# Gated cross-attention followed by an expert-routed feed-forward block, batch 64

A Trainium2 kernel in raw Bass, and a series of changes to it. Each change is traced through the code, then its result is given.

The attention phase handles 64 batches in 16 groups of four. One step of index g overlaps the projections of group g, the scores and softmax of group g - 1, the output projection and router of group g - 2, and the loads for group g + 1. Within a step every compute engine walks s = 0 to 15, and a unit of four heads passes through `Exp`, the fp16 split, transposes, values and normalisation at fixed lags (`LE` 0 up to `LD` 6). Operands are split into high and low parts so that matrix products keep more precision, and buffers such as `m_ps`, `x_in` (also viewed as `xlnT`) and `wraw` (also viewed as `mask`) are reused. Every order between engines is set by explicit semaphore counts that rise through the whole phase; later phases gather the rows for each expert, run the experts and combine the results.

## The inputs

The reference program's inputs, by name, type and shape:

~~~text
x: float32 [64, 128, 256]
ctx_1024: float32 [64, 128, 256]
mask_BxSxS2_ff1: float32 [64, 128, 128]
g_xattn: float32 [1]
g_ffn: float32 [1]
L0_xattn_Wq: float32 [256, 256]
L0_xattn_bq: float32 [256]
L0_xattn_Wk: float32 [256, 256]
L0_xattn_bk: float32 [256]
L0_xattn_Wv: float32 [256, 256]
L0_xattn_bv: float32 [256]
L0_xattn_Wo: float32 [256, 256]
L0_xattn_bo: float32 [256]
L0_ffn_gate_w: float32 [8, 256]
L0_ffn_w_gate: float32 [8, 1024, 256]
L0_ffn_w_up: float32 [8, 1024, 256]
L0_ffn_w_down: float32 [8, 256, 1024]
~~~

## The kernel

This version passes the check below. Parts that the changes do not touch are left out, as marked.

~~~python
from contextlib import ExitStack
import concourse.bass as bass
from concourse import mybir
F32 = mybir.dt.float32
F32R = mybir.dt.float32r
F16 = mybir.dt.float16
BF16 = mybir.dt.bfloat16
ALU = mybir.AluOpType
ACT = mybir.ActivationFunctionType
AXX = mybir.AxisListType.X
B, S, D = 64, 128, 256
H, DH = 16, 16
E, FF, K = 8, 1024, 32
P = 128
DC = D // P
FC = FF // P
GB = 4
G = B // GB
T = GB * S
HU = 4
UB = H // HU
U = GB * UB
HC = P // DH
VP = 3 * DH
EPS = 1e-5
RB = P // E
RT = B // RB
EC = P // K
SLOTS = B * K
NT = SLOTS // 512
class Chain:
    def __init__(self, eng, sem, base=0):
        self.eng, self.sem, self.base, self.n = eng, sem, base, 0
    def mark(self, ins):
        self.n += 1
        ins.then_inc(self.sem, 1)
    def settle(self):
        self.eng.wait_ge(self.sem, self.base + self.n)
    def link(self, ins):
        self.mark(ins)
        self.settle()
class Room:
    def __init__(self, nc, ctx, tag):
        self.nc, self.ctx, self.tag = nc, ctx, tag
    def sb(self, name, shape, dt):
        return self.ctx.enter_context(self.nc.sbuf_tensor(f"{self.tag}_{name}", shape, dt))
    def ps(self, name, shape, dt):
        return self.ctx.enter_context(self.nc.psum_tensor(f"{self.tag}_{name}", shape, dt))
    def sem(self, name):
        return self.ctx.enter_context(self.nc.semaphore(f"{self.tag}_{name}"))
def raw(ap):
    return ap.bitcast(F32)
def constants(nc, keep, a):
# ... lines 54 to 63 left out
    with ExitStack() as ctx:
# ... lines 65 to 69 left out
        def _(sp):
            sp.dma_start(g[:, 0:1], a["g_xattn"].partition_broadcast(P)).then_inc(loaded, 16)
            sp.dma_start(g[:, 1:2], a["g_ffn"].partition_broadcast(P)).then_inc(loaded, 16)
        @block.scalar
        def _(act):
            act.wait_ge(loaded, 32)
            nc.scalar.activation(c["tg"][:], g[:], ACT.Tanh).then_inc(pooled, 1)
        @block.gpsimd
        def _(pool):
            chain = Chain(pool, pool_link)
            for name in ("id32", "id16", "idb"):
                chain.mark(nc.gpsimd.memset(c[name][:], 0.0))
            chain.mark(nc.gpsimd.memset(c["own"][:], 1.0))
            chain.mark(nc.gpsimd.iota(c["slot"][:], pattern=[[1, K]], base=0, channel_multiplier=0,
                                      allow_small_or_imprecise_dtypes=True))
            chain.settle()
            for name in ("id32", "id16", "idb"):
                chain.mark(nc.gpsimd.affine_select(out=c[name][:], in_=c[name][:], compare_op=ALU.not_equal, fill=1.0,
                                                   base=0, pattern=[[-1, P]], channel_multiplier=1))
            for half in range(DC):
# ... lines 90 to 95 left out
LE, LH, LO, LT, LP, LD = 0, 2, 2, 4, 5, 6
def attention(nc, c, a, x2_dram, xln_dram):
    with ExitStack() as ctx:
        r = Room(nc, ctx, "a")
        WN = ("q", "k", "v", "o")
# ... lines 101 to 111 left out
        yT = r.sb("yT", [P, DC, T], F32)
        yhi = r.sb("yhi", [P, DC, T], F32R)
        ylo = r.sb("ylo", [P, DC, T], F32R)
        mask = wraw[:].rearrange("p c n -> p (c n)").rearrange("p (b q) -> p b q", b=GB)
        far = r.sb("far", [P, 2, GB, S], F32)
        stats = r.sb("stats", [P, 2, GB, 6], F32)
        mv = r.sb("mv", [P, 2, GB, 2], F32)
        rstd = r.sb("rstd", [P, 2, GB], F32)
        xn = r.sb("xn", [P, GB, D], F32)
        xnhi = r.sb("xnhi", [P, DC, T], F32R)
        xnlo = r.sb("xnlo", [P, DC, T], F32R)
        qhi = r.sb("qhi", [P, 2, DC, T], F32R)
        qlo = r.sb("qlo", [P, 2, DC, T], F32R)
        kk = r.sb("kk", [P, 2, DC, T], F32R)
        kb = [r.sb(f"kb{i}", [P, 2, DC, HC, 2 * S], F32R) for i in range(2)]
        v32 = r.sb("v32", [P, 2, D], F32)
        vr = r.sb("vr", [P, 2, D], F32)
        v3 = r.sb("v3", [P, 2, GB, H, 3, DH], BF16)
        negs = r.sb("negs", [P, 2, HU, S], F32)
        negmax = r.sb("negmax", [P, 2, HU], F32)
        prob = r.sb("prob", [P, 4, HU, S], F32)
        sums = r.sb("sums", [P, GB, H], F32)
        rinv = r.sb("rinv", [P, 2, H], F32)
        phl = r.sb("phl", [P, 4, 2, HU, S], F16)
        pT = r.sb("pT", [P, 2, 2, HU, S], F16)
        osum = r.sb("osum", [P, 2, H // 2, DH], F32)
        on = r.sb("on", [P, 2, GB, D], F32)
        ohi, olo = xnhi, xnlo
        x2 = r.sb("x2", [P, GB, D], F32)
        xln = r.sb("xln", [P, GB, D], F32)
        xlnT = x_in[:].rearrange("p b d -> p (b d)").rearrange("p (c t) -> p c t", c=DC)
        lg = r.sb("lg", [P, GB, E], F32)
        lgx = r.sb("lgx", [P, GB, E], F32)
        lmax = r.sb("lmax", [P, GB], F32)
        lsum = r.sb("lsum", [P, GB], F32)
        score_ps = [r.ps(f"score{i}", [P, HU, S], F32) for i in range(2)]
        pT_ps = [r.ps(f"pT_ps{i}", [P, 2, HU, S], F16) for i in range(2)]
        o_ps = [r.ps(f"o_ps{i}", [P, 512], F32) for i in range(2)]
        m_ps = [r.ps(f"m_ps{i}", [P, 512], F32) for i in range(2)]
        w_loaded, w_split, w_link = r.sem("w_loaded"), r.sem("w_split"), r.sem("w_link")
        w_hi = r.sem("w_hi")
        const_loaded, bias_ready = r.sem("const_loaded"), r.sem("bias_ready")
        kb_zero = r.sem("kb_zero")
        x_loaded, y_loaded, mask_loaded, xres_loaded = (r.sem(n) for n in ("x_loaded", "y_loaded", "mask_loaded", "xres_loaded"))
        y_split, yhi_ready = r.sem("y_split"), r.sem("yhi_ready")
        ln_link, ln2_link, soft_link, on_link = (r.sem(n) for n in ("ln_link", "ln2_link", "soft_link", "on_link"))
        stats_ready, rstd_ready, xn_ready, rstd_link = (r.sem(n) for n in ("stats_ready", "rstd_ready", "xn_ready", "rstd_link"))
        xnT_full, xnhi_ready, xn_split = r.sem("xnT_full"), r.sem("xnhi_ready"), r.sem("xn_split")
        q_full, qhi_ready, q_split = r.sem("q_full"), r.sem("qhi_ready"), r.sem("q_split")
# ... lines 161 to 167 left out
        pT_out = [r.sem("pT_out_even"), r.sem("pT_out_odd")]
        o_read, on_ready = r.sem("o_read"), r.sem("on_ready")
        oT_full, ohi_ready, o_split = r.sem("oT_full"), r.sem("ohi_ready"), r.sem("o_split")
        wo_full, x2_ready, stats2_ready, rstd2_ready, xln_ready = (
# ... lines 172 to 177 left out
        y_v = a["ctxT"].rearrange("(c p) (g t) -> g p c t", p=P, t=T)
        mask_v = a["mask"].rearrange("(g b) q k -> g q b k", b=GB)
        x2_v = x2_dram.rearrange("(g b) p d -> g p b d", b=GB)
        xln_v = xln_dram.rearrange("(g b) p d -> g p b d", b=GB)
# ... lines 182 to 194 left out
        def by_head(t):
            return t[:].rearrange("p b (h d) -> p (b h) d", d=DH)
        def v_parts(par, n):
            return [v3[:, par, 2 * n:2 * n + 2, :, i, :].rearrange("p b h d -> p (b h) d") for i in range(3)]
        def lagging(g, s, lag, has_b, has_c):
            if s >= lag:
                return (s - lag, 1, (g - 1) * U + s - lag) if has_b else None
            return (s - lag + U, 2, (g - 2) * U + s - lag + U) if has_c else None
        def early(n, first):
            return isinstance(n, int) and n < first
        A_XT, A_Q, A_K, A_V = 0, 1, 3, 4
        C_OT, C_WO, C_LNT, C_LG = 8, 9, 14, 15
        C_RSTD = 13
        L_STATS, L_Y, L_XN, A_FAR = 7, 8, 10, 3
        block = ctx.enter_context(nc.Block())
        @block.sync
        def _(sp):
            for n, name in enumerate(WN):
                if n:
                    sp.wait_ge(w_split, n)
                sp.dma_start(wraw[:], a[f"w{name}T"].rearrange("(c p) n -> p c n", p=P)).then_inc(w_loaded, 16)
            sp.dma_start(gateT[:], a["gateT"].rearrange("(c p) n -> p c n", p=P)).then_inc(const_loaded, 16)
            with nc.allow_non_contiguous_dma(reason="bias columns, once"):
                sp.dma_start(bqk[:, 0, :], a["bq"].rearrange("(c p) -> p c", p=P)).then_inc(const_loaded, 16)
                sp.dma_start(bqk[:, 1, :], a["bk"].rearrange("(c p) -> p c", p=P)).then_inc(const_loaded, 16)
            sp.dma_start(bvo[:, 0, :], a["bv"].partition_broadcast(P)).then_inc(const_loaded, 16)
            sp.dma_start(bvo[:, 1, :], a["bo"].partition_broadcast(P)).then_inc(const_loaded, 16)
            def step(g, par, has_a, has_b, has_c, has_l):
                if has_l:
                    if not early(g, 0):
                        if not early(g, 3):
                            sp.wait_ge(lg_full, g - 2)
                        sp.wait_ge(y_split, (g + 1) * 2)
                        sp.wait_ge(xn_ready, g + 1)
                    sp.dma_start(x_in[:], x_v[g + 1]).then_inc(x_loaded, 16)
                    sp.dma_start(yT[:], y_v[g + 1]).then_inc(y_loaded, 16)
                if has_a:
                    if not early(g, 1):
                        sp.wait_ge(far_ready, g)
                    else:
                        sp.wait_ge(w_split, 4)
                    sp.dma_start(mask, mask_v[g]).then_inc(mask_loaded, 16)
                if has_c:
                    if not early(g, 3):
                        sp.wait_ge(x2_ready, (g - 2) * 2)
                    sp.dma_start(x_res[:], x_v[g - 2]).then_inc(xres_loaded, 16)
                for pair in range(2):
                    if has_a:
                        sp.wait_ge(k_split, (g + 1) * 2)
                        if not early(g, 1):
                            sp.wait_ge(score_full, g * U - U // 2 + pair * U // 2)
                        for h in range(HC):
                            for x in range(2):
                                sp.dma_start(raw(kb[pair][h * DH:(h + 1) * DH, x, :, h, :]),
                                             raw(kk[h * DH:(h + 1) * DH, x, :, pair * 2 * S:(pair + 1) * 2 * S])
                                             ).then_inc(k_spread[pair], 16)
                    if has_c and pair == 0:
                        sp.wait_ge(x2_ready, (g - 1) * 2)
                        sp.dma_start(x2_v[g - 2], x2[:]).then_inc(x2_stored, 16)
                if has_c:
                    sp.wait_ge(xln_ready, g - 1)
                    sp.dma_start(xln_v[g - 2], xln[:]).then_inc(xln_stored, 16)
            sp.wait_ge(kb_zero, 2)
# ... lines 258 to 261 left out
        def _(pool):
# ... lines 263 to 272 left out
            def step(g, par, has_a, has_b, has_c, has_l):
                for s in range(U):
                    if at := lagging(g, s, LO, has_b, has_c):
                        v, back, u = at
                        pool.wait_ge(phi_ready, u + 1)
                        nc.gpsimd.tensor_tensor(phl[:, v % 4, 1], prob[:, v % 4], phl[:, v % 4, 0],
                                                ALU.subtract).then_inc(plo_ready, 1)
                    if has_l and s == L_STATS:
                        pool.wait_ge(stats_ready, g + 2)
                        rsqrt(0, stats_ready, rstd_ready, 1 + (g + 2) + (0 if early(g, 2) else g - 2))
                    if has_l and s == L_Y:
                        for h in range(DC):
                            pool.wait_ge(yhi_ready, g + 2)
                            nc.gpsimd.tensor_tensor(ylo[:, h, :], yT[:, h, :], yhi[:, h, :], ALU.subtract).then_inc(y_split, 1)
                    if has_c and s == 2:
                        pool.wait_ge(xres_loaded, (g - 1) * 16)
                        nc.gpsimd.tensor_tensor(x_res[:], x_res[:], bvo[:, 1:2, :].to_broadcast([P, GB, D]),
                                                ALU.add).then_inc(xres_biased, 1)
                    if has_c and s == C_RSTD:
                        pool.wait_ge(stats2_ready, g - 1)
                        norms = G if isinstance(g, int) and g >= G - 1 else g + 2
                        rsqrt(1, stats2_ready, rstd2_ready, 1 + norms + (g - 1))
                    if has_a and s in (A_V + 2, A_V + 4):
                        n = (s - A_V) // 2 - 1
                        v1, v2, v3_ = v_parts(par, n)
                        pool.wait_ge(v1_ready, g * 2 + n + 1)
                        nc.gpsimd.tensor_tensor(by_head(vr), by_head(v32), v1, ALU.subtract).then_inc(vr_ready, 1)
                        pool.wait_ge(v2_ready, g * 2 + n + 1)
                        nc.gpsimd.tensor_tensor(v3_, by_head(vr), v2, ALU.subtract).then_inc(v_ready, 1)
            steps(pool, step)
        @block.tensor
        def _(pe):
            pe.wait_ge(w_split, 4)
            pe.wait_ge(const_loaded, 80)
            def three(out, whi_, wlo_, xhi_, xlo_, first, last):
# ... lines 308 to 310 left out
            def step(g, par, has_a, has_b, has_c, has_l):
                old = 1 - par
                def scores(s):
                    b, m = s // UB, s % UB
                    ch, h0 = m // 2, (m % 2) * HU
                    pair, t = b // 2, slice((b % 2) * S, (b % 2 + 1) * S)
                    u = (g - 1) * U + s
# ... lines 318 to 324 left out
                    q2 = qlo[:, old, ch, b * S:(b + 1) * S]
                    k1 = kb[pair][:, 0, ch, h0:h0 + HU, t]
                    k2 = kb[pair][:, 1, ch, h0:h0 + HU, t]
                    three(score_ps[s % 2][:], q1, q2, k1, k2, True, True).then_inc(score_full, 1)
                def transposes(v, back, u):
                    pe.wait_ge(plo_ready, u + 1)
                    if not early(u, 2):
                        pe.wait_ge(pT_out[v % 2], (g - back) * (U // 2) + v // 2)
                    for part in range(2):
                        for h in range(HU):
                            last = nc.tensor.transpose(pT_ps[v % 2][:, part, h, :], phl[:, v % 4, part, h, :], c["id16"][:])
                    last.then_inc(pT_full, 1)
                def values(v, back, u):
                    b, m = v // UB, v % UB
                    pe.wait_ge(v_ready, (g - back + 1) * 2)
                    pe.wait_ge(pT_out[v % 2], (g - back) * (U // 2) + v // 2 + 1)
                    if m % 2 == 0 and not early(u, UB):
                        pe.wait_ge(o_read, (g - back) * GB * 2 + b * 2 + m // 2 - 1)
                    bank = o_ps[m // 2]
                    for h in range(HU):
                        at = ((m % 2) * HU + h) * VP
                        for part in range(2):
                            last = nc.tensor.matmul(bank[:, at:at + VP], pT[:, v % 2, part, h, :],
                                                    v3[:, old if back == 1 else par, b, m * HU + h, :, :].rearrange("p n d -> p (n d)"),
                                                    start=(part == 0), stop=(part == 1))
                    last.then_inc(pv_done, 1)
                for s in range(U):
# ... lines 352 to 357 left out
                    if has_c and s == C_OT:
                        pe.wait_ge(on_ready, (g - 1) * GB * 2)
                        if has_a:
                            pe.wait_ge(v32_ready, (g + 1) * 2)
                        else:
                            pe.wait_ge(v32_ready, G * 2)
                            pe.wait_ge(lgx_ready, g - 2)
# ... lines 365 to 377 left out
                        if b % 2:
                            last.then_inc(wo_full, 1)
                    if has_c and s == C_LNT:
                        pe.wait_ge(xln_ready, g - 1)
                        for ch in range(DC):
                            for b in range(GB):
                                last = nc.tensor.transpose(m_ps[ch][:, b * S:(b + 1) * S],
                                                           xln[:, b, ch * P:(ch + 1) * P], c["id32"][:])
                            last.then_inc(xlnT_full, 1)
                    if has_c and s == C_LG:
                        pe.wait_ge(xlnT_out, (g - 1) * 2)
                        for b in range(GB):
                            for ch in range(DC):
                                last = nc.tensor.matmul(m_ps[0][:, b * E:(b + 1) * E], xlnT[:, ch, b * S:(b + 1) * S],
                                                        gateT[:, ch, :], start=(ch == 0), stop=(ch == DC - 1))
                        last.then_inc(lg_full, 1)
                    if has_a and s == A_XT:
                        pe.wait_ge(xn_ready, g + 1)
                        if not early(g, 3):
                            pe.wait_ge(lgx_ready, g - 2)
                            pe.wait_ge(xlnT_out, (g - 2) * 2)
                        elif not early(g, 1):
                            pe.wait_ge(v32_ready, g * 2)
                        for ch in range(DC):
                            for b in range(GB):
                                last = nc.tensor.transpose(m_ps[ch][:, b * S:(b + 1) * S],
                                                           xn[:, b, ch * P:(ch + 1) * P], c["id32"][:])
                            last.then_inc(xnT_full, 1)
                    if has_a and s in (A_Q, A_K):
                        name, hi, lo, full = ("q", xnhi, xnlo, q_full) if s == A_Q else ("k", yhi, ylo, k_full)
                        if s == A_Q:
                            pe.wait_ge(xn_split, (g + 1) * 2)
                        else:
                            pe.wait_ge(y_split, (g + 1) * 2)
                            pe.wait_ge(yhi_ready, g + 1)
                            pe.wait_ge(q_split, (g + 1) * 2)
                        for n in range(DC):
                            for ch in range(DC):
                                last = three(m_ps[n][:], whi[name][:, ch, n * P:(n + 1) * P],
                                             wlo[name][:, ch, n * P:(n + 1) * P], hi[:, ch, :], lo[:, ch, :],
                                             ch == 0, ch == DC - 1)
                            last.then_inc(full, 1)
                    if has_a and A_V <= s < A_V + GB:
# ... lines 421 to 423 left out
                        t = slice(b * S, (b + 1) * S)
                        for ch in range(DC):
                            last = three(m_ps[b // 2][:, (b % 2) * D:(b % 2 + 1) * D], yhi[:, ch, t], ylo[:, ch, t],
                                         whi["v"][:, ch, :], wlo["v"][:, ch, :], ch == 0, ch == DC - 1)
                        if b % 2:
                            last.then_inc(v_full, 1)
            steps(pe, step)
        @block.scalar
        def _(act):
            for n, name in enumerate(WN):
                act.wait_ge(w_loaded, 16 * (n + 1))
                nc.scalar.activation(whi[name][:], wraw[:], ACT.Copy, scale=-0.25 if name == "q" else 1.0).then_inc(w_hi, 1)
            act.wait_ge(bias_ready, 1)
            def step(g, par, has_a, has_b, has_c, has_l):
                for s in range(U):
                    if at := lagging(g, s, LE, has_b, has_c):
                        v, back, u = at
                        b, m = v // UB, v % UB
                        act.wait_ge(negs_ready, u + 1)
                        if not early(u, 4):
                            act.wait_ge(plo_ready, u - 3)
                        if m == 0 and not early(u, U):
                            act.wait_ge(on_ready, (g - back - 1) * GB * 2 + (b + 1) * 2)
                        for h in range(HU):
                            last = nc.scalar.activation(prob[:, v % 4, h, :], negs[:, v % 2, h, :], ACT.Exp, scale=-1.0,
                                                        bias=negmax[:, v % 2, h:h + 1],
                                                        accum_out=sums[:, b, m * HU + h:m * HU + h + 1])
                        last.then_inc(prob_ready, 1)
                    if (at := lagging(g, s, LT, has_b, has_c)) and at[0] % 2 == 0:
                        v, back, u = at
                        act.wait_ge(pT_full, u + 1)
                        if not early(u, 2):
                            act.wait_ge(pv_done, u - 1)
                        nc.scalar.activation(pT[:, 0], pT_ps[0][:], ACT.Copy).then_inc(pT_out[0], 1)
                    if has_c and s == C_OT:
                        for ch in range(DC):
                            act.wait_ge(oT_full, (g - 2) * 2 + ch + 1)
                            act.wait_ge(q_full, (g + 1 if has_a else G) * 2)
                            nc.scalar.activation(ohi[:, ch, :], m_ps[ch][:], ACT.Copy).then_inc(ohi_ready, 1)
                    if has_c and s == C_LNT:
                        for ch in range(DC):
                            act.wait_ge(xlnT_full, (g - 2) * 2 + ch + 1)
                            act.wait_ge(xn_ready, g + 2 if has_l else G)
                            nc.scalar.activation(xlnT[:, ch, :], m_ps[ch][:], ACT.Copy).then_inc(xlnT_out, 1)
                    if has_c and s == C_LG:
                        act.wait_ge(lgx_ready, g - 1)
                        nc.scalar.activation(lgx[:], lg[:], ACT.Exp).then_inc(lg_out, 1)
                    if has_a and s == A_XT:
                        for ch in range(DC):
                            act.wait_ge(xnT_full, g * 2 + ch + 1)
                            if not early(g, 3):
                                act.wait_ge(wo_full, (g - 2) * 2)
                            elif not early(g, 1):
                                act.wait_ge(q_full, g * 2)
                            nc.scalar.activation(xnhi[:, ch, :], m_ps[ch][:], ACT.Copy).then_inc(xnhi_ready, 1)
                    if has_a and s == A_Q:
                        for ch in range(DC):
                            act.wait_ge(q_full, g * 2 + ch + 1)
                            if not early(g, 2):
                                act.wait_ge(score_full, (g - 1) * U)
                            nc.scalar.activation(qhi[:, par, ch, :], m_ps[ch][:], ACT.Identity,
# ... lines 485 to 493 left out
                    if has_a and s in (A_V + 2, A_V + 4):
                        n = (s - A_V) // 2 - 1
                        v1, v2, _ = v_parts(par, n)
                        act.wait_ge(v32_ready, g * 2 + n + 1)
                        if not early(g, 2):
                            act.wait_ge(pv_done, (g - 1) * U)
                        nc.scalar.activation(v1, by_head(v32), ACT.Copy).then_inc(v1_ready, 1)
# ... lines 501 to 504 left out
        def _(dve):
            for n, name in enumerate(WN):
                dve.wait_ge(w_hi, n + 1)
                nc.vector.scalar_tensor_tensor(out=wlo[name][:], in0=wraw[:], scalar=-0.25 if name == "q" else 1.0,
                                               in1=whi[name][:], op0=ALU.mult, op1=ALU.subtract).then_inc(w_split, 1)
            dve.wait_ge(const_loaded, 80)
            nc.vector.tensor_scalar(bvo[:, 1, :], bvo[:, 1, :], c["tg"][:, 0:1], None, ALU.mult).then_inc(w_link, 1)
# ... lines 512 to 514 left out
            def norm(x_tile, out, n, chain, ready, rstd_done, count, done):
                for b in range(GB):
                    chain.mark(nc.vector.bn_stats(stats[:, n, b, :], x_tile[:, b, :]))
                chain.settle()
                nc.vector.tensor_copy(after[:, 2 + n:3 + n], stats[:, n, 0, 0:1])
# ... lines 520 to 528 left out
            def step(g, par, has_a, has_b, has_c, has_l):
                old = 1 - par
                for s in range(U):
                    if has_b:
                        u = (g - 1) * U + s
                        b = s // UB
                        dve.wait_ge(score_full, u + 1)
                        if s == 0:
                            dve.wait_ge(far_ready, g)
                        if not early(u, 2):
                            dve.wait_ge(prob_ready, u - 1)
                        nc.vector.tensor_copy(after[:, s % 2:s % 2 + 1], score_ps[s % 2][:, 0, 0:1])
                        for h in range(HU):
                            last = nc.vector.tensor_tensor_reduce(
                                out=negs[:, s % 2, h, :], in0=score_ps[s % 2][:, h, :], in1=far[:, old, b, :], scale=1.0,
                                scalar=3.0e38, op0=ALU.add, op1=ALU.min, accum_out=negmax[:, s % 2, h:h + 1])
                        last.then_inc(negs_ready, 1)
                    if at := lagging(g, s, LH, has_b, has_c):
                        v, back, u = at
                        dve.wait_ge(prob_ready, u + 1)
                        if not early(u, 4):
                            dve.wait_ge(pT_full, u - 3)
                        nc.vector.tensor_copy(phl[:, v % 4, 0], prob[:, v % 4]).then_inc(phi_ready, 1)
                    if (at := lagging(g, s, LT, has_b, has_c)) and at[0] % 2:
                        v, back, u = at
                        dve.wait_ge(pT_full, u + 1)
                        if not early(u, 2):
                            dve.wait_ge(pv_done, u - 1)
                        nc.vector.tensor_copy(pT[:, 1], pT_ps[1][:]).then_inc(pT_out[1], 1)
                    if (at := lagging(g, s, LD, has_b, has_c)) and at[0] % 2:
                        v, back, u = at
                        b, half = v // UB, (v % UB) // 2
                        n = (g - back) * (U // 2) + (v - 1) // 2
                        hs = slice(half * HC, (half + 1) * HC)
                        chain = Chain(dve, on_link, n)
                        chain.mark(nc.vector.reciprocal(rinv[:, b % 2, hs], sums[:, b, hs]))
                        dve.wait_ge(pv_done, u + 1)
                        nc.vector.tensor_reduce(osum[:, half], o_ps[half][:, 0:HC * VP].rearrange("p (h n d) -> p h d n", n=3, d=DH),
                                                AXX, ALU.add).then_inc(o_read, 1)
                        chain.settle()
                        dve.wait_ge(o_read, n + 1)
                        nc.vector.tensor_tensor(
                            on[:, old if back == 1 else par, b, half * P:(half + 1) * P].rearrange("p (h d) -> p h d", d=DH),
                            osum[:, half], rinv[:, b % 2, hs].unsqueeze(2).to_broadcast([P, HC, DH]), ALU.mult).then_inc(on_ready, 1)
                    if has_a and s == A_FAR:
                        dve.wait_ge(mask_loaded, (g + 1) * 16)
                        nc.vector.tensor_scalar(far[:, par], mask, -1.0, -1e9, ALU.add, ALU.mult).then_inc(far_ready, 1)
                    if has_l and s == L_STATS:
                        dve.wait_ge(x_loaded, (g + 2) * 16)
                        norm(x_in, xn, 0, Chain(dve, ln_link, (g + 1) * GB), stats_ready, None, None, None)
                    if has_l and s == L_Y:
                        dve.wait_ge(y_loaded, (g + 2) * 16)
                        if has_a:
                            dve.wait_ge(v_full, (g + 1) * 2)
                        nc.vector.tensor_copy(yhi[:], yT[:]).then_inc(yhi_ready, 1)
                    if has_l and s == L_XN:
                        if has_a:
                            dve.wait_ge(xnT_full, (g + 1) * 2)
                        normalise(x_in, xn, 0, rstd_ready, g + 2, xn_ready)
                    if has_c and s == C_OT:
                        for ch in range(DC):
                            dve.wait_ge(ohi_ready, (g - 2) * 2 + ch + 1)
                            nc.vector.tensor_tensor(olo[:, ch, :], m_ps[ch][:], ohi[:, ch, :], ALU.subtract).then_inc(o_split, 1)
                    if has_c and s in (C_WO + 1, C_WO + 3):
                        n = (s - C_WO) // 2
                        dve.wait_ge(wo_full, (g - 2) * 2 + n + 1)
                        if n == 0:
                            dve.wait_ge(xres_biased, g - 1)
                            if not early(g, 3):
                                dve.wait_ge(x2_stored, (g - 2) * 16)
                        nc.vector.scalar_tensor_tensor(
# ... lines 600 to 609 left out
                    if has_c and s == C_LG:
# ... lines 611 to 617 left out
                        chain.link(nc.vector.tensor_reduce(lsum[:], lgx[:], AXX, ALU.add))
                        chain.link(nc.vector.reciprocal(lmax[:], lsum[:]))
                        chain.link(nc.vector.tensor_tensor(lgx[:], lgx[:], lmax[:].unsqueeze(2).to_broadcast([P, GB, E]), ALU.mult))
                        chain.link(nc.vector.tensor_copy(c["aff"][:, bass.ds((g - 2) * (GB * E), GB * E)],
# ... lines 622 to 636 left out
                    if has_a and s in (A_V + 1, A_V + 3):
                        n = (s - A_V) // 2
                        dve.wait_ge(v_full, g * 2 + n + 1)
                        if not early(g, 1) or n:
                            dve.wait_ge(v_ready, g * 2 + n)
                        nc.vector.tensor_tensor(v32[:], m_ps[n][:].rearrange("p (b d) -> p b d", b=2),
# ... lines 643 to 683 left out
        def later(g):
            return not isinstance(g, int) or g > 1
        @block.sync
        def _(sp):
            def load(g, par):
                sp.dma_start(xg[:, par], xln_v[g]).then_inc(x_loaded[par], 16)
            load(0, 0)
            load(1, 1)
            def step(g, par):
                sp.wait_ge(ghi_ready, (g + 1) * 4)
                sp.wait_ge(glo_ready, (g + 1) * 4)
                for x, t in ((0, ghi), (1, glo)):
                    for ch in range(DC):
                        dst = rows_dram[x, ch, g].rearrange("e p n -> p e n")
                        sp.dma_start(dst, raw(t[:, par, ch]).rearrange("p e b k -> p e (b k)")).then_inc(stored[par], 16)
            def step_and_load(g, par):
                step(g, par)
                load(g + 2, par)
# ... lines 702 to 752 left out
            def step(g, par):
                act.wait_ge(x_loaded[par], (g - par) * 8 + 16)
                if not isinstance(g, int) or g > 0:
                    act.wait_ge(x_full, g * 4)
                nc.scalar.activation(xhi[:], xg[:, par], ACT.Copy).then_inc(xhi_ready, 1)
                act.wait_ge(hot_ready, g + 1)
                if not isinstance(g, int) or g > 0:
                    act.wait_ge(g_full, g)
                nc.scalar.activation(hotb[:], hot[:, par].bitcast(F32), ACT.Copy).then_inc(hotb_ready, 1)
                for ch in range(DC):
                    for n in range(2):
                        act.wait_ge(x_full, g * 4 + ch * 2 + n + 1)
                        if later(g) and ch == 0 and n == 0:
                            act.wait_ge(stored[par], (g - par) * 32)
                        nc.scalar.activation(ghi[:, par, ch, :, 2 * n:2 * n + 2, :].rearrange("p e b k -> p b e k"),
                                             x_ps[ch * 2 + n][:], ACT.Copy).then_inc(ghi_ready, 1)
                act.wait_ge(hT_full, g + 1)
                nc.scalar.activation(c["onehotT"][:, bass.ds(g * GB, GB)], hT_ps[:], ACT.Copy).then_inc(hT_out, 1)
            pairs(act, step)
        @block.gpsimd
        def _(pool):
            def step(g, par):
                pool.wait_ge(xhi_ready, g + 1)
                nc.gpsimd.tensor_tensor(xlo[:], xg[:, par], xhi[:], ALU.subtract).then_inc(xlo_ready, 1)
            pairs(pool, step)
# ... lines 778 to 803 left out
            def step(g, par):
                if later(g):
                    dve.wait_ge(g_full, g - 1)
                nc.vector.tensor_copy(aff_now[:, par], aff3[:, bass.ds(g * GB, GB)]).then_inc(g_link, 1)
                nc.vector.tensor_tensor(hot[:, par].rearrange("p b e k -> p (b e) k"),
                                        pos[:, bass.ds(g * (GB * E), GB * E)].unsqueeze(2).to_broadcast([P, GB * E, K]),
                                        c["slot"][:].unsqueeze(1).to_broadcast([P, GB * E, K]), ALU.is_equal).then_inc(hot_ready, 1)
                for ch in range(DC):
                    for n in range(2):
                        dve.wait_ge(ghi_ready, g * 4 + ch * 2 + n + 1)
                        nc.vector.tensor_tensor(glo[:, par, ch, :, 2 * n:2 * n + 2, :].rearrange("p e b k -> p b e k"),
                                                x_ps[ch * 2 + n][:],
                                                ghi[:, par, ch, :, 2 * n:2 * n + 2, :].rearrange("p e b k -> p b e k"),
                                                ALU.subtract).then_inc(glo_ready, 1)
                dve.wait_ge(g_full, g + 1)
                if not isinstance(g, int) or g > 0:
                    dve.wait_ge(g_out, g)
                nc.vector.tensor_tensor(gsel[:].rearrange("p (b h) n -> p b h n", h=DC),
                                        g_ps[:].rearrange("p (b h) n -> p b h n", h=DC),
                                        c["own"][:].rearrange("p h n e -> p h (n e)").unsqueeze(1).to_broadcast([P, GB, DC, 3 * E]),
                                        ALU.mult).then_inc(g_read, 1)
                dve.wait_ge(g_read, g + 1)
                nc.vector.tensor_reduce(c["gating"][:, bass.ds(g * GB, GB), :].rearrange("p b h -> p (b h)"),
                                        gsel[:], AXX, ALU.add).then_inc(g_out, 1)
            pairs(dve, step)
def experts(nc, c, a, rows_dram, out_dram):
    with ExitStack() as ctx:
        r = Room(nc, ctx, "e")
        WK = ("g", "u", "d")
# ... lines 833 to 857 left out
        NG = T // S
# ... lines 859 to 865 left out
        def later(e, n=0):
            return not isinstance(e, int) or e > n
        @block.sync
        def _(sp):
            def load_weights(e, n):
                k = WK[n]
                if later(e) or n:
                    sp.wait_ge(w_split, e * 3 + n)
                sp.dma_start(stage[:].rearrange("p (c i) -> p c i", c=shape[k][1]), w_view[k][e]).then_inc(w_loaded, 16)
            def chunk_in(e, n):
# ... lines 876 to 910 left out
        def _(pe):
            def expert(e, par):
                hi, lo = whi[par], wlo[par]
                pe.wait_ge(w_split, (e + 1) * 3)
                def down(n, j):
                    t = (e * NT + n) * FC + j
# ... lines 917 to 990 left out
        def _(dve):
            def split_lo(e, par, n):
                k = WK[n]
                dve.wait_ge(w_hi, e * 3 + n + 1)
                nc.vector.tensor_tensor(wlo[par][k][:], stage[:].rearrange("p (c i) -> p c i", c=shape[k][1]), whi[par][k][:],
                                        ALU.subtract).then_inc(w_split, 1)
            def rows_out(e, n):
                for g in range(2):
# ... lines 999 to 1030 left out
def combine(nc, c, a, x2_dram, rows_out_dram, y_dram):
    CB = 2
    with ExitStack() as ctx:
# ... lines 1034 to 1050 left out
        N = B // CB
# ... lines 1052 to 1058 left out
        def later(n, k=0):
            return not isinstance(n, int) or n > k
        @block.sync
        def _(sp):
            def step(n, par):
                if later(n, 1):
                    sp.wait_ge(lo_ready, n - 1)
                    sp.wait_ge(y_ready, n - 1)
                sp.dma_start(rows[:, par], rows_v[n]).then_inc(loaded[par], 16)
                sp.dma_start(xres[:, par], x2_v[n]).then_inc(res_loaded[par], 16)
            pairs(sp, step)
        @block.gpsimd
        def _(pool):
            def step(n, par):
                if later(n, 1):
                    pool.wait_ge(full, n - 1)
                nc.gpsimd.tensor_copy(hot[:, par], c["onehotT"][:, bass.ds(n * CB, CB)]).then_inc(hot_ready, 1)
            pairs(pool, step)
        @block.scalar
        def _(act):
            def step(n, par):
                act.wait_ge(gate_ready, n + 1)
                act.wait_ge(loaded[par], (n - par) * 8 + 16)
                if later(n, 1):
                    act.wait_ge(full, n - 1)
                for b in range(CB):
                    for h in range(DC):
                        last = nc.scalar.activation(rhi[:, par, b, h, :], rows[:, par, b, h, :], ACT.Copy,
                                                    scale=gate[:, par, b, h:h + 1])
                last.then_inc(hi_ready, 1)
                act.wait_ge(y_ready, n + 1)
                act.dma_start(y_v[n], y[:, par]).then_inc(stored[par], 16)
# ... lines 1091 to 1095 left out
            def step(n, par):
                pe.wait_ge(hot_ready, n + 1)
                pe.wait_ge(lo_ready, n + 1)
                if later(n, 1):
                    pe.wait_ge(y_ready, n - 1)
                for b in range(CB):
                    for h in range(DC):
                        for part, x in enumerate((rhi, rlo)):
                            last = nc.tensor.matmul(ps[par][:, b, :], hot[:, par, b, h, :], x[:, par, b, h, :],
                                                    start=(h == 0 and part == 0), stop=(h == DC - 1 and part == 1))
                last.then_inc(full, 1)
# ... lines 1107 to 1109 left out
            def step(n, par):
                if later(n, 1):
                    dve.wait_ge(lo_ready, n - 1)
                    dve.wait_ge(hi_ready, n - 1)
                nc.vector.tensor_copy(gate[:, par], c["gating"][:, bass.ds(n * CB, CB), :]).then_inc(gate_ready, 1)
                dve.wait_ge(hi_ready, n + 1)
                for b in range(CB):
                    for h in range(DC):
                        last = nc.vector.scalar_tensor_tensor(out=rlo[:, par, b, h, :], in0=rows[:, par, b, h, :],
                                                              scalar=gate[:, par, b, h:h + 1], in1=rhi[:, par, b, h, :],
                                                              op0=ALU.mult, op1=ALU.subtract)
                last.then_inc(lo_ready, 1)
                dve.wait_ge(full, n + 1)
                dve.wait_ge(res_loaded[par], (n - par) * 8 + 16)
                if later(n, 1):
                    dve.wait_ge(stored[par], (n - par) * 8)
                nc.vector.scalar_tensor_tensor(out=y[:, par], in0=ps[par][:], scalar=c["tg"][:, 1:2], in1=xres[:, par],
                                               op0=ALU.mult, op1=ALU.add).then_inc(y_ready, 1)
            pairs(dve, step)
def program(nc, a, y_dram):
    x2_dram = nc.dram_tensor("x2_scratch", [B, S, D], F32, kind="Internal").ap()
    xln_dram = nc.dram_tensor("xln_scratch", [B, S, D], F32, kind="Internal").ap()
    rows_in = nc.dram_tensor("rows_in", [2, DC, G, E, P, GB * K], F32, kind="Internal").ap()
    rows_out = nc.dram_tensor("rows_out", [B, E, K, D], F32, kind="Internal").ap()
# ... lines 1134 to 1141 left out
def kernel(x, ctx_1024, mask_BxSxS2_ff1, g_xattn, g_ffn, L0_xattn_Wq, L0_xattn_bq, L0_xattn_Wk, L0_xattn_bk,
# ... lines 1143 to 1156 left out
    aps = {k: nc.dram_tensor(k, v.shape, mybir.dt.from_np(v.dtype), kind="ExternalInput").ap() for k, v in arrays.items()}
    y = nc.dram_tensor("y", (B, S, D), F32, kind="ExternalOutput").ap()
# ... lines 1159 to 1162 left out
~~~

## The check

Each version is built for the chip and then run in the instruction-level simulator with its race detector on. The run must end, and the outputs must be finite and agree with the reference within bounds. A version can fail by a data race (a PSUM bank conflict among them), a semaphore race, a deadlock, NaN or inf, wrong values, a read of memory that it has not written, or a refusal by the build. The simulator fills memory that was never written with NaN and refuses most reads of bytes that still belong to an earlier tile.

## Change 1, to the kernel above

~~~diff
--- before.py
+++ after.py
@@ -130,7 +130,7 @@
         negs = r.sb("negs", [P, 2, HU, S], F32)
         negmax = r.sb("negmax", [P, 2, HU], F32)
         prob = r.sb("prob", [P, 4, HU, S], F32)
-        sums = r.sb("sums", [P, GB, H], F32)
+        sums = r.sb("sums", [P, 2, H], F32)
         rinv = r.sb("rinv", [P, 2, H], F32)
         phl = r.sb("phl", [P, 4, 2, HU, S], F16)
         pT = r.sb("pT", [P, 2, 2, HU, S], F16)
@@ -222,10 +222,10 @@
             def step(g, par, has_a, has_b, has_c, has_l):
                 if has_l:
                     if not early(g, 0):
+                        sp.wait_ge(xn_ready, g + 1)
                         if not early(g, 3):
                             sp.wait_ge(lg_full, g - 2)
                         sp.wait_ge(y_split, (g + 1) * 2)
-                        sp.wait_ge(xn_ready, g + 1)
                     sp.dma_start(x_in[:], x_v[g + 1]).then_inc(x_loaded, 16)
                     sp.dma_start(yT[:], y_v[g + 1]).then_inc(y_loaded, 16)
                 if has_a:
@@ -442,12 +442,12 @@
                         act.wait_ge(negs_ready, u + 1)
                         if not early(u, 4):
                             act.wait_ge(plo_ready, u - 3)
-                        if m == 0 and not early(u, U):
-                            act.wait_ge(on_ready, (g - back - 1) * GB * 2 + (b + 1) * 2)
+                        if m == 0 and not early(u, 2 * UB):
+                            act.wait_ge(on_ready, (g - back) * GB * 2 + (b - 1) * 2)
                         for h in range(HU):
                             last = nc.scalar.activation(prob[:, v % 4, h, :], negs[:, v % 2, h, :], ACT.Exp, scale=-1.0,
                                                         bias=negmax[:, v % 2, h:h + 1],
-                                                        accum_out=sums[:, b, m * HU + h:m * HU + h + 1])
+                                                        accum_out=sums[:, b % 2, m * HU + h:m * HU + h + 1])
                         last.then_inc(prob_ready, 1)
                     if (at := lagging(g, s, LT, has_b, has_c)) and at[0] % 2 == 0:
                         v, back, u = at
@@ -561,7 +561,7 @@
                         n = (g - back) * (U // 2) + (v - 1) // 2
                         hs = slice(half * HC, (half + 1) * HC)
                         chain = Chain(dve, on_link, n)
-                        chain.mark(nc.vector.reciprocal(rinv[:, b % 2, hs], sums[:, b, hs]))
+                        chain.mark(nc.vector.reciprocal(rinv[:, b % 2, hs], sums[:, b % 2, hs]))
                         dve.wait_ge(pv_done, u + 1)
                         nc.vector.tensor_reduce(osum[:, half], o_ps[half][:, 0:HC * VP].rearrange("p (h n d) -> p h d n", n=3, d=DH),
                                                 AXX, ALU.add).then_inc(o_read, 1)
~~~

The change cuts `sums` to two slots indexed by `b % 2`, has the `Exp` wait for an `on_ready` count two batches back, and moves a `xn_ready` wait earlier. Two things are to be checked: whether the new `on_ready` count covers the `reciprocal` that last read the slot, and whether the vector engine reaches that count without needing `ohi_ready` or other marks issued after the waiting `Exp`.

Counted over all groups, the batch of an `Exp` is N = (g - back) * 4 + b, so the new wait asks `on_ready` for 2 * (N - 1): both halves of every batch through N - 2, which last held slot `b % 2`. Each `on_ready` mark follows `chain.settle()`, which waits for the `reciprocal`'s `on_link` mark. The count covers the reader.

The last of those marks comes at lag `LD` = 6, one trip of s after the waiting `Exp`. In step g = 2, b = 0 asks for 8 - 2 = 6, and the sixth mark is v = 11 at s = 1. Behind that `Exp`, at s = 0, stand the scalar engine's seventh `pT_out[0]` mark and its `xnhi_ready` marks.

An `Exp` let through there is held at s = 8, where printed lines close the circle. There b = 2 asks for 8 + 2 = 10, and the tenth mark is v = 3 at s = 9. At s = 8 the vector engine's `C_OT` branch waits for `ohi_ready` >= 1, which the scalar engine issues behind that `Exp`. The scalar engine never leaves step 2.

Verdict: it deadlocks.

Result: the version deadlocked.

~~~text
DeadlockException: Deadlock detected!
simulate(): machine quiescent with 27 timeline(s) still parked — deadlock:
  core 0 I-1595: parked on SemWait { wait: SyncWait { sync_type: semaphore, id: 149, ant_name: Some("a_pT_out_even"), wait_mode: sem_ge_imm, wait_value: Some(7), wait_reg: None }, receive_overhead_ns: 12 }
  core 0 I-206: parked on SemWait { wait: SyncWait { sync_type: semaphore, id: 132, ant_name: Some("a_k_split"), wait_mode: sem_ge_imm, wait_value: Some(6), wait_reg: None }, receive_overhead_ns: 0 }
  core 0 I-5575: parked on DeviceAcquire { device: Engine { engine: Activation, component: WAIT_STAGE }, role: OTHER, parts: DeviceParts { mask: 65535, mode: 0 } }
[cut]
~~~

## Change 2, to the kernel above

~~~diff
--- before.py
+++ after.py
@@ -231,9 +231,7 @@
                 if has_a:
                     if not early(g, 1):
                         sp.wait_ge(far_ready, g)
-                    else:
-                        sp.wait_ge(w_split, 4)
-                    sp.dma_start(mask, mask_v[g]).then_inc(mask_loaded, 16)
+                    sp.dma_start(mask[:], mask_v[g]).then_inc(mask_loaded, 16)
                 if has_c:
                     if not early(g, 3):
                         sp.wait_ge(x2_ready, (g - 2) * 2)
~~~

The change drops the sync engine's `w_split` wait before the first load of `mask`, which is a view of `wraw`, and writes the destination as `mask[:]`. Two things are to be checked: whether the remaining waits order that load after the last read of `wraw` by the weight split, and whether `mask[:]` names the same bytes and shape as `mask`.

For each weight the scalar engine copies `wraw` into `whi`, and the vector engine's `scalar_tensor_tensor` then reads `wraw` after `w_hi` >= n + 1. The fourth split is the last reader. In step g = 0 the sync engine, before loading `x_v[1]`, waits for `y_split` >= 2. Pool gives those two marks in the preceding step, after `yhi_ready` >= 1. That mark is on `nc.vector.tensor_copy(yhi[:], yT[:])`, which the vector engine issues after all four splits, the `bvo` scaling and the first `norm`. The Trainium skill's PSUM page says that this queue is strict FIFO and that an engine-attached increment fires on completion, so `y_split` = 2 places the `mask` load after the fourth split. From g = 1 on, `far_ready` >= g orders each load after the previous read of `mask`.

`mask` is already an access pattern: `wraw` viewed as 128 partitions by 512 elements, then as `[128, 4, 128]`. A full slice on the first index keeps offset, steps and counts, so `mask[:]` matches `mask_v[g]`, shaped q, b, k, exactly as `mask` does.

Verdict: it passes the check.

Result: the version passed the check.

## Change 3, to the kernel above

~~~diff
--- before.py
+++ after.py
@@ -447,7 +447,7 @@
                         for h in range(HU):
                             last = nc.scalar.activation(prob[:, v % 4, h, :], negs[:, v % 2, h, :], ACT.Exp, scale=-1.0,
                                                         bias=negmax[:, v % 2, h:h + 1],
-                                                        accum_out=sums[:, b, m * HU + h:m * HU + h + 1])
+                                                        accum_out=sums[:, b % 2, m * HU + h:m * HU + h + 1])
                         last.then_inc(prob_ready, 1)
                     if (at := lagging(g, s, LT, has_b, has_c)) and at[0] % 2 == 0:
                         v, back, u = at
~~~

The change makes the `Exp` accumulate its row sums into `sums[:, b % 2, ...]`, while the shape of `sums` and the `reciprocal` that reads it stay as they are. Two things are to be checked: whether every `sums[:, b, hs]` that the `reciprocal` reads has been written for that batch, and whether the `on_ready` wait keeps each written row intact until its reader is done.

The `Exp` of a unit writes four columns, from `m * HU`, in row `b % 2`, so b = 0, 1, 2, 3 fill rows 0, 1, 0, 1. The buffer keeps `GB` = 4 rows, and the `reciprocal` still takes `sums[:, b, hs]`. In step g = 1, at lag `LD` = 6, v = 1, 3, 5 and 7 fall at s = 7, 9, 11 and 13 and read rows 0 and 1, which are filled. At s = 15, v = 9 gives b = 2 and half = 0, so the read is `sums[:, 2, 0:8]`. The sums of units 8 and 9 went to `sums[:, 0, 0:8]`. Row 2 has received nothing, and the `reciprocal` reads unwritten memory.

The `on_ready` wait is skipped below u = 16, although row 0 is rewritten from u = 8. That `Exp` needs `negs_ready` >= 9, marked at vector trip s = 8, behind the settled `reciprocal` of s = 7; u = 10 likewise follows s = 9. Rows 0 and 1 therefore stay intact for their readers. Row 2 is the fault, and on a chip the softmax would divide by leftover bytes.

Verdict: it reads memory that it has not written, or goes out of bounds.

Result: the version read memory that it had not written, or went out of bounds.

~~~text
RuntimeError: Attempt to read data for sbuf tensor a_sums (id: 53) accessed memory that's uninitialized
~~~

## Change 4, to the kernel above

~~~diff
--- before.py
+++ after.py
@@ -130,7 +130,7 @@
         negs = r.sb("negs", [P, 2, HU, S], F32)
         negmax = r.sb("negmax", [P, 2, HU], F32)
         prob = r.sb("prob", [P, 4, HU, S], F32)
-        sums = r.sb("sums", [P, GB, H], F32)
+        sums = r.sb("sums", [P, 2, H], F32)
         rinv = r.sb("rinv", [P, 2, H], F32)
         phl = r.sb("phl", [P, 4, 2, HU, S], F16)
         pT = r.sb("pT", [P, 2, 2, HU, S], F16)
@@ -222,10 +222,10 @@
             def step(g, par, has_a, has_b, has_c, has_l):
                 if has_l:
                     if not early(g, 0):
+                        sp.wait_ge(xn_ready, g + 1)
                         if not early(g, 3):
                             sp.wait_ge(lg_full, g - 2)
                         sp.wait_ge(y_split, (g + 1) * 2)
-                        sp.wait_ge(xn_ready, g + 1)
                     sp.dma_start(x_in[:], x_v[g + 1]).then_inc(x_loaded, 16)
                     sp.dma_start(yT[:], y_v[g + 1]).then_inc(y_loaded, 16)
                 if has_a:
@@ -447,7 +447,7 @@
                         for h in range(HU):
                             last = nc.scalar.activation(prob[:, v % 4, h, :], negs[:, v % 2, h, :], ACT.Exp, scale=-1.0,
                                                         bias=negmax[:, v % 2, h:h + 1],
-                                                        accum_out=sums[:, b, m * HU + h:m * HU + h + 1])
+                                                        accum_out=sums[:, b % 2, m * HU + h:m * HU + h + 1])
                         last.then_inc(prob_ready, 1)
                     if (at := lagging(g, s, LT, has_b, has_c)) and at[0] % 2 == 0:
                         v, back, u = at
@@ -561,7 +561,7 @@
                         n = (g - back) * (U // 2) + (v - 1) // 2
                         hs = slice(half * HC, (half + 1) * HC)
                         chain = Chain(dve, on_link, n)
-                        chain.mark(nc.vector.reciprocal(rinv[:, b % 2, hs], sums[:, b, hs]))
+                        chain.mark(nc.vector.reciprocal(rinv[:, b % 2, hs], sums[:, b % 2, hs]))
                         dve.wait_ge(pv_done, u + 1)
                         nc.vector.tensor_reduce(osum[:, half], o_ps[half][:, 0:HC * VP].rearrange("p (h n d) -> p h d n", n=3, d=DH),
                                                 AXX, ALU.add).then_inc(o_read, 1)
~~~

The change cuts `sums` to two slots indexed by `b % 2` in the `Exp` and the `reciprocal`, and moves the sync engine's `xn_ready` wait ahead of two others. Two things are to be checked: whether the waits before an `Exp` order its write after the `reciprocal` of the batch that last held the slot, and whether the reordered waits still guard the loads of `x_in` and `yT`.

Number batches N and vector trips (g - 1) * 16 + s over all groups. Half h of a row is read by the `reciprocal` of unit 4(N - 2) + 2h + 1 for the slot's former batch N - 2; lag `LD` = 6 puts it in trip 4N + 2h - 1. The units that rewrite those eight columns are u = 4N + 2h and the next one. Their `Exp` waits for `negs_ready` >= u + 1, and the vector engine gives that mark in trip u, one or two trips later. Between the two stands `chain.settle()`, which holds the vector engine until the `reciprocal`'s `on_link` mark has arrived. For N = 2: u = 8 follows the read at s = 7, and u = 10 the read at s = 9. The `on_ready` wait reaches back four batches, yet `negs_ready` supplies the order for two slots.

In the sync engine all three waits still precede both `dma_start` calls, with no transfer between them, and the counts only rise. `xn_ready` guards the normalising reads of `x_in`, `lg_full` the router's reads through `xlnT`, and `y_split` the reads of `yT`.

Verdict: it passes the check.

Result: the version passed the check.
